# Graph transformer block: edge message passing, linear attention, gated expert feed-forward

A Trainium2 kernel in raw Bass, and a series of changes to it. Each change is traced through the code, then its result is given.

For each layer, GPSIMD gathers source rows of `table` by chunks of 512 edges, the vector engine adds the weighted edge term, and the scalar engine applies Relu into `message`. The tensor engine multiplies each chunk's messages by the one-hot tiles in `oh`, which cover 32 destinations from the chunk's smallest one, and the vector engine's `flush` adds the resulting bank into a window of `aggT`. Edges outside the window carry their destination in `remT` and go through `general`, which runs when `left_i` is 1 and sweeps `NW` windows per chunk. Two dense stages with batch normalisation follow in each layer; linear attention runs beside layer 0, and a gated expert feed-forward closes the block. All order between engines comes from counted semaphores such as `summed`, `window_done`, `flushed`, `slow_add` and `mm1_done`.

## The inputs

The reference program's inputs, by name, type and shape:

~~~text
x: float32 [1250, 512]
src: int32 [40000]
dst: int32 [40000]
edge_weight1: float32 [40000, 1]
L0_gnn_eps: float32 [4]
L0_gnn_We: float32 [4, 1, 512]
L0_gnn_be: float32 [4, 512]
L0_gnn_W1: float32 [4, 512, 512]
L0_gnn_b1: float32 [4, 512]
L0_gnn_gamma: float32 [4, 512]
L0_gnn_beta: float32 [4, 512]
L0_gnn_W2: float32 [4, 512, 512]
L0_gnn_b2: float32 [4, 512]
L0_mix_Wq: float32 [512, 512]
L0_mix_bq: float32 [512]
L0_mix_Wk: float32 [512, 512]
L0_mix_bk: float32 [512]
L0_mix_Wv: float32 [512, 512]
L0_mix_bv: float32 [512]
L0_mix_Wp: float32 [512, 512]
L0_mix_bp: float32 [512]
L0_ffn_Ws: float32 [512, 8]
L0_ffn_bs: float32 [8]
L0_ffn_W1: float32 [8, 512, 256]
L0_ffn_b1: float32 [8, 256]
L0_ffn_W2: float32 [8, 256, 512]
L0_ffn_b2: float32 [8, 512]
~~~

## The kernel

This version passes the check below. Parts that the changes do not touch are left out, as marked.

~~~python
import concourse.bass as bass
from concourse import mybir
from contextlib import ExitStack
def build_gps_block(nc, io, out):
    f32, i32 = mybir.dt.float32, mybir.dt.int32
    ALU, ACT, AX = mybir.AluOpType, mybir.ActivationFunctionType, mybir.AxisListType
    P = 128
    N, D = io["x"].shape
    E = io["src"].shape[0]
    L = io["L0_gnn_W1"].shape[0]
    NE, _, F = io["L0_ffn_W1"].shape
    HD = D // 8
    EPS = 1e-5
    KD = D // P
    KF = F // P
    NT = -(-N // P)
    LAST = N - (NT - 1) * P
    CUT = [(0, 512), (512, 512), (1024, N - 1024)]
    TILES_OF_CUT = [range(0, 4), range(4, 8), range(8, NT)]
    U = 4
    CE = U * P
    NC = -(-E // CE)
    FULL = E // CE
    TAIL = E - FULL * CE
    assert NC == FULL + 1 and 0 < TAIL <= P and FULL % 3 == 0
    ITER = FULL // 3
    WIN = 32
    NW = -(-N // WIN)
    AW = N + WIN + 2
    FAR = 4000.0
    BIG = 8000.0
    SPANS = [(2 * j, 2) for j in range(NT)] + [(2 * NT + j, 1) for j in range(ITER - 2 * NT)]
    PIECES = len(SPANS)
    OUT_TILES = [range(j * NT // (PIECES - NT), (j + 1) * NT // (PIECES - NT)) for j in range(PIECES - NT)]
    def rows(t):
        return LAST if t == NT - 1 else P
    with ExitStack() as ctx:
        def sb(name, shape, dt=f32):
            return ctx.enter_context(nc.sbuf_tensor(name, shape, dt))
        def sem(name):
            return ctx.enter_context(nc.semaphore(name))
        table = nc.dram_tensor("x_table", [N, D], f32).ap()
# ... lines 43 to 47 left out
        ew1 = ring[:, 0:NE * KD * F].rearrange("p (e k f) -> p e k f", e=NE, k=KD)
        onehot = sb("onehot", [P, (FULL * U + 1) * WIN])
        oh = onehot[:, :].rearrange("p (t j) -> p t j", j=WIN)
        ew2 = onehot[:, 0:NE * KF * D].rearrange("p (e k f) -> p e k f", e=NE, k=KF)
        aggT = sb("aggT", [P, KD, AW])
# ... lines 53 to 64 left out
        mix = sb("mix", [P, NT, D])
        edge_rows = mix[0:NC, 0:7, :]
        relT = mix[:, 8, 0:NC * U].rearrange("p (c u) -> p c u", u=U)
        we_bc = sb("we_bc", [P, D])
# ... lines 69 to 84 left out
        ident = sb("ident", [P, P])
        iota_i = sb("iota_i", [P, WIN], i32)
        iota = sb("iota", [P, WIN])
        ones = sb("ones", [P, P])
        pad_i = sb("pad_i", [P, 1], i32)
# ... lines 90 to 99 left out
        ksum = sb("ksum", [P, KD])
        f_oh = sb("f_oh", [P, U, WIN])
        f_rem = sb("f_rem", [P, U])
        ws = sb("ws", [P, KD, NE])
# ... lines 104 to 106 left out
        ps = [ctx.enter_context(nc.psum_tensor(f"ps{i}", [P, 512], f32)) for i in range(8)]
# ... lines 108 to 140 left out
        got = [sem(f"got{k}") for k in range(3)]
        summed = sem("summed")
        relu_done = sem("relu_done")
        window_done = sem("window_done")
# ... lines 145 to 150 left out
        slow_win = sem("slow_win")
        slow_add = sem("slow_add")
        slow_go = sem("slow_go")
        stats_ready = sem("stats_ready")
        qkv_done = sem("qkv_done")
        mix_t = sem("mix_t")
# ... lines 157 to 164 left out
        mix_done = sem("mix_done")
        mm1_done = sem("mm1_done")
        shift_ready = sem("shift_ready")
        z_ready = sem("z_ready")
        mm2_done = sem("mm2_done")
        x_ready = sem("x_ready")
        rowT = sem("rowT")
        staged = sem("staged")
        x2_ready = sem("x2_ready")
        lnT = sem("lnT")
        lnT_out = sem("lnT_out")
        logits_done = sem("logits_done")
        l_exp_in = sem("l_exp_in")
        l_exp = sem("l_exp")
        gate_ready = sem("gate_ready")
        gateT_done = sem("gateT_done")
        gateT_out = sem("gateT_out")
        gb_done = sem("gb_done")
        gb_taken = sem("gb_taken")
        h_done = sem("h_done")
        h_ready = sem("h_ready")
        y_done = sem("y_done")
        y_taken = sem("y_taken")
        block = ctx.enter_context(nc.Block())
        NPAR = L * KD
        @block.sync
        def _(sp):
            sp.wait_ge(pads_ready, 1)
            sp.dma_start(xrow[:, 0:NT - 1, :], io["x"][0:(NT - 1) * P, :].rearrange("(t p) d -> p t d", p=P)).then_inc(x_loaded, 16)
            sp.dma_start(xrow[0:LAST, NT - 1, :], io["x"][(NT - 1) * P:N, :]).then_inc(x_loaded, 16)
            sp.wait_ge(pads_ready, 4)
            for j, name in ((0, "src"), (1, "dst"), (2, "edge_weight1")):
                flat = io[name] if name != "edge_weight1" else io[name].rearrange("e a -> (e a)")
                dst = edge_rows[:, j, :] if name == "edge_weight1" else edge_rows[:, j, :].bitcast(i32)
                sp.dma_start(dst[0:FULL, :], flat[0:FULL * CE].rearrange("(c e) -> c e", e=CE)).then_inc(edges_loaded, 16)
                sp.dma_start(dst[FULL:NC, 0:TAIL], flat[FULL * CE:E].rearrange("(c e) -> c e", c=1)).then_inc(edges_loaded, 16)
            for a, name in enumerate(("b1", "gamma", "beta", "b2")):
                sp.dma_start(params_row[a * NPAR:(a + 1) * NPAR, :],
                             io["L0_gnn_" + name].rearrange("l (c p) -> (l c) p", p=P)).then_inc(small_loaded, 16)
            sp.dma_start(params_row[4 * NPAR:, :], io["L0_ffn_b1"].rearrange("e (c p) -> (e c) p", p=P)).then_inc(small_loaded, 16)
            sp.dma_start(eps_bc[:, :], io["L0_gnn_eps"].rearrange("(a l) -> a l", a=1).to_broadcast([P, L])).then_inc(small_loaded, 16)
            sp.dma_start(be_bc[:, :], io["L0_gnn_be"][0:1, :].to_broadcast([P, D])).then_inc(be_loaded, 16)
            sp.dma_start(we_bc[:, :], io["L0_gnn_We"][0, :, :].to_broadcast([P, D])).then_inc(we_loaded, 16)
            sp.dma_start(wq, io["L0_mix_Wq"].rearrange("(k p) n -> p k n", p=P)).then_inc(mixw_loaded, 16)
            sp.dma_start(wk, io["L0_mix_Wk"].rearrange("(k p) n -> p k n", p=P)).then_inc(mixw_loaded, 16)
            sp.dma_start(wv[:, :, :], io["L0_mix_Wv"].rearrange("(k p) n -> p k n", p=P)).then_inc(mixw_loaded, 16)
            sp.dma_start(qkbias[:, 0:D], io["L0_mix_bq"].rearrange("(a n) -> a n", a=1)).then_inc(mixw_loaded, 16)
            sp.dma_start(qkbias[:, D:], io["L0_mix_bk"].rearrange("(a n) -> a n", a=1)).then_inc(mixw_loaded, 16)
            sp.dma_start(bv_bc, io["L0_mix_bv"].rearrange("(a n) -> a n", a=1).to_broadcast([P, D])).then_inc(mixw_loaded, 16)
            for t in range(NT):
                sp.wait_ge(xp_ready, t + 1)
                sp.dma_start(table[t * P:t * P + rows(t), :], xplus[0:rows(t), t, :]).then_inc(table_stored[t % 2], 16)
            sp.dma_start(bp_bc[:, :], io["L0_mix_bp"].rearrange("(a n) -> a n", a=1).to_broadcast([P, D])).then_inc(bp_loaded, 16)
            sp.wait_ge(qkv_done, 3 * NT)
            sp.dma_start(wp, io["L0_mix_Wp"].rearrange("(k p) n -> p k n", p=P)).then_inc(wp_loaded, 16)
            sp.dma_start(w2[:, :, :], io["L0_gnn_W2"][0].rearrange("(k p) n -> p k n", p=P)).then_inc(w2_loaded, 16)
            for t in range(NT):
                if t == 0:
                    sp.wait_ge(kvblk_ready, 1)
                else:
                    sp.wait_ge(mix_done, t)
                sp.dma_start(xtile[0:rows(t), :], io["x"][t * P:t * P + rows(t), :]).then_inc(xtile_loaded, 16)
            sp.wait_ge(mix_done, NT)
            sp.dma_start(w1[:, :, :], io["L0_gnn_W1"][0].rearrange("(k p) n -> p k n", p=P)).then_inc(w1_loaded, 16)
            with sp.Fori(1, L) as l:
                sp.wait_ge(summed, l * NC)
                sp.dma_start(we_bc[:, :], io["L0_gnn_We"].rearrange("l a d -> (l a) d")[bass.ds(l, 1), :].to_broadcast([P, D])).then_inc(we_loaded, 16)
                sp.dma_start(be_bc[:, :], io["L0_gnn_be"][bass.ds(l, 1), :].to_broadcast([P, D])).then_inc(be_loaded, 16)
                sp.wait_ge(mm1_done, l * 4)
                sp.dma_start(w1[:, :, :], io["L0_gnn_W1"].rearrange("l (k p) n -> p (l k) n", p=P)[:, bass.ds(l * KD, KD), :]).then_inc(w1_loaded, 16)
                sp.wait_ge(mm2_done, l * 12)
                sp.dma_start(w2[:, :, :], io["L0_gnn_W2"].rearrange("l (k p) n -> p (l k) n", p=P)[:, bass.ds(l * KD, KD), :]).then_inc(w2_loaded, 16)
                for t in range(NT):
                    sp.wait_ge(staged, (l - 1) * NT + t + 1)
                    sp.dma_start(table[t * P:t * P + rows(t), :], stage[0:rows(t), t % 2, :]).then_inc(table_stored[t % 2], 16)
            sp.wait_ge(mm1_done, (L - 1) * 4 + 1)
            for e in range(NE):
                sp.dma_start(ew1[:, e, :, :], io["L0_ffn_W1"][e].rearrange("(k p) f -> p k f", p=P)).then_inc(ffn_loaded, 16)
                sp.dma_start(ew2[:, e, :, :], io["L0_ffn_W2"][e].rearrange("(k p) f -> p k f", p=P)).then_inc(ffn_loaded, 16)
            sp.dma_start(b2rows, io["L0_ffn_b2"]).then_inc(b2_loaded, 16)
            sp.dma_start(ws[:, :, :], io["L0_ffn_Ws"].rearrange("(k p) e -> p k e", p=P)).then_inc(b2_loaded, 16)
            sp.dma_start(bs_bc[:, :], io["L0_ffn_bs"].rearrange("(a e) -> a e", a=1).to_broadcast([P, NE])).then_inc(b2_loaded, 16)
            for t in range(NT):
                sp.wait_ge(y_taken, (NE - 1) * NT + t + 1)
                sp.dma_start(out[t * P:t * P + rows(t), :], mix[0:rows(t), t, :]).then_inc(out_stored, 16)
            sp.wait_ge(out_stored, NT * 16)
        @block.gpsimd
        def _(gp):
            gp.memset(xrow[:, NT - 1, :], 0.0).then_inc(pads_ready, 1)
            gp.memset(edge_rows[:, 0, :], 0.0).then_inc(pads_ready, 1)
            gp.memset(edge_rows[:, 1, :].bitcast(i32), int(FAR)).then_inc(pads_ready, 1)
            gp.memset(edge_rows[:, 2, :], 0.0).then_inc(pads_ready, 1)
            gp.memset(ident[:, :], 0.0).then_inc(iota_made, 1)
            gp.memset(ones[:, :], 1.0).then_inc(iota_made, 1)
            gp.iota(iota_i[:, :], [[1, WIN]], base=0, channel_multiplier=0).then_inc(iota_made, 1)
            gp.wait_ge(iota_made, 3)
            gp.affine_select(out=ident[:, :], in_=ident[:, :], compare_op=ALU.not_equal, fill=1.0, base=0,
                             pattern=[[-1, P]], channel_multiplier=1).then_inc(ident_ready, 1)
            def gather(k, u, done):
                gp.indirect_dma_start(out=gathered[:, k, u, :], out_offset=None, in_=table[:, :],
                                      in_offset=bass.IndirectOffsetOnAxis(ap=idx_slot[:, k, u:u + 1], axis=0)
                                      ).then_inc(done, 16)
            def messages(l):
                for b in range(2):
                    gp.wait_ge(table_stored[b], (l + 1) * (NT // 2) * 16)
                gp.wait_ge(idx_ready, l * NC + 3)
                gp.sem_inc(gather_go)
                with gp.Fori(0, ITER) as i:
                    for k in range(3):
                        gp.wait_ge(idx_ready, l * NC + i * 3 + k + 1)
                        gp.sem_inc(gather_go)
                        for u in range(U):
                            gather(k, u, got[k])
                gp.wait_ge(idx_ready, l * NC + FULL + 1)
                gp.sem_inc(gather_go)
                gather(0, 0, got[0])
                left = gp.value_load(left_i[0:1, 0:1], min_val=0, max_val=1)
                with gp.If(left > 0):
                    with gp.Fori(0, NC) as c:
                        gp.wait_ge(slow_idx, l * NC + c + 1)
                        gp.sem_inc(gather_go)
                        for u in range(U):
                            gather(0, u, slow_got)
            gp.wait_ge(prep_done, 1)
            gp.wait_ge(prepT, NT)
            gp.sem_inc(gather_go)
            messages(0)
            with gp.Fori(1, L) as l:
                messages(l)
        @block.vector
        def _(v):
            n = [0]
            def step(ins):
                ins.then_inc(dve, 1)
                n[0] += 1
                v.wait_ge(dve, n[0])
            def root_of_var(mvv, cnt, s):
                step(v.tensor_scalar(sc[:, 0, 0:cnt], mvv, EPS, None, ALU.add))
                v.sem_inc(root_in)
                v.wait_ge(act_root, s)
                step(v.reciprocal(sc[:, 2, 0:cnt], sc[:, 1, 0:cnt]))
                step(v.tensor_tensor(sc[:, 4, 0:cnt], sc[:, 0, 0:cnt], sc[:, 2, 0:cnt], ALU.mult))
                step(v.tensor_tensor(sc[:, 5, 0:cnt], sc[:, 4, 0:cnt], sc[:, 2, 0:cnt], ALU.mult))
                step(v.tensor_scalar(sc[:, 6, 0:cnt], sc[:, 5, 0:cnt], -0.5, 1.5, ALU.mult, ALU.add))
                step(v.tensor_tensor(sc[:, 3, 0:cnt], sc[:, 2, 0:cnt], sc[:, 6, 0:cnt], ALU.mult))
            v.wait_ge(x_loaded, 32)
            for t in range(NT):
                step(v.bn_stats(stats[:, t, :], xrow[:, t, :]))
                step(v.bn_aggr(mv[:, t, :], stats[:, t, :]))
            root_of_var(mv[:, :, 1], NT, 1)
            v.wait_ge(be_loaded, 16)
            for t in range(NT):
                ins = v.tensor_scalar(xrow[:, t, :], xrow[:, t, :], mv[:, t, 0:1], sc[:, 3, t:t + 1], ALU.subtract, ALU.mult)
                ins.then_inc(ln_ready, 1)
                v.wait_ge(ln_ready, t + 1)
                v.tensor_tensor(xplus[:, t, :], xrow[:, t, :], be_bc[:, :], ALU.add).then_inc(xp_ready, 1)
            v.wait_ge(edges_loaded, 96)
            step(v.tensor_copy(edge_rows[:, 3, :], edge_rows[:, 0, :].bitcast(i32)))
            step(v.tensor_copy(edge_rows[:, 4, :], edge_rows[:, 1, :].bitcast(i32)))
            step(v.tensor_reduce(edge_sc[:, 0:1], edge_rows[:, 4, :], AX.X, ALU.min))
            step(v.tensor_scalar(edge_rows[:, 5, :], edge_rows[:, 4, :], edge_sc[:, 0:1], None, ALU.subtract))
            step(v.tensor_scalar(edge_rows[:, 6, :], edge_rows[:, 5, :], float(WIN), BIG, ALU.is_lt, ALU.mult))
            step(v.tensor_tensor(edge_rows[:, 6, :], edge_rows[:, 6, :], edge_rows[:, 4, :], ALU.add))
            step(v.tensor_reduce(edge_sc[:, 1:2], edge_rows[:, 6, :], AX.X, ALU.min))
            v.sem_inc(edges_ready)
            v.wait_ge(iota_made, 3)
            step(v.tensor_copy(iota[:, :], iota_i[:, :]))
            def chunked(m):
                return ps[m][:, 0:U * NC].rearrange("p (u c) -> p c u", u=U)
            v.wait_ge(edgeT, 4)
            step(v.tensor_copy(idxT[:, 0:NC, :], chunked(0)))
            step(v.tensor_copy(idxT[:, NC:NC + 2, :], idxT[:, 1:3, :]))
            v.sem_inc(idxT_ready)
            step(v.tensor_copy(wT[:, :, :], chunked(1)))
            step(v.tensor_copy(relT, chunked(2)))
            step(v.tensor_copy(remT[:, :, :], chunked(3)))
            v.wait_ge(edgeT, 5)
            step(v.tensor_copy(base_i[:, :], ps[4][0:1, 0:NC]))
            step(v.tensor_copy(left_f[:, 0:NC], ps[4][0:1, P:P + NC]))
            step(v.tensor_reduce(left_f[:, NC:NC + 1], left_f[:, 0:NC], AX.X, ALU.min))
            step(v.tensor_scalar(left_i[:, :], left_f[:, NC:NC + 1], FAR, None, ALU.is_lt))
            step(v.tensor_copy(params[:, :], ps[5][:, 0:4 * NPAR + NE * KF]))
            nt1 = FULL * U + 1
            rel = mix[:, 8, 0:nt1].unsqueeze(2).to_broadcast([P, nt1, WIN])
            step(v.tensor_tensor(oh, iota[:, :].unsqueeze(1).to_broadcast([P, nt1, WIN]), rel, ALU.is_equal))
            v.wait_ge(small_loaded, 96)
            step(v.tensor_scalar(eps1[:, :], eps_bc[:, :], 1.0, None, ALU.add))
            step(v.memset(aggT[:, :, N:AW], 0.0))
            v.wait_ge(xnT_ready, NT)
            for k in range(KD):
                step(v.tensor_scalar(aggT[:, k, 0:N], xT[:, k, :], eps1[:, 0:1], None, ALU.mult))
            v.sem_inc(flushed)
            v.sem_inc(flushed)
            v.sem_inc(flushed)
            v.sem_inc(prep_done)
            prep_steps = n[0]
            def add_edges(l, k, c, uses, first, tiles=U):
                v.wait_ge(got[k], uses)
                for u in range(tiles):
                    ins = v.scalar_tensor_tensor(out=gathered[:, k, u, :], in0=we_bc[:, :], scalar=wT[:, bass.ds(c, 1), u:u + 1].rearrange("p a b -> p (a b)"),
                                                 in1=gathered[:, k, u, :], op0=ALU.mult, op1=ALU.add)
                ins.then_inc(summed, 1)
            def flush(l, k, c):
                base = v.value_load(base_i[0:1, bass.ds(c, 1)], min_val=0, max_val=N - 1)
                v.wait_ge(window_done, l * NC + c + 4)
                v.wait_ge(flushed, l * (NC + 1) + 3 + c)
                at = aggT[:, :, bass.ds(base, WIN)]
                v.tensor_tensor(at, ps[k][:, 0:KD * WIN].rearrange("p (a b) -> p a b", a=KD), at, ALU.add).then_inc(flushed, 1)
            GOT0 = ITER * U * 16 + 16
            GOT = ITER * U * 16
            def piece(l, lo, count):
                with v.Fori(lo, lo + count) as i:
                    for k in range(3):
                        c = i * 3 + k
                        add_edges(l, k, c, l * (GOT0 if k == 0 else GOT) + i * (U * 16) + U * 16, 0)
                        flush(l, (k + 1) % 3, c - 2)
# ... lines 381 to 388 left out
                        if j >= NT:
                            beside(j)
                        first = 1 if j == 0 else 0
                        piece(l, lo + first, count - first)
                        if j < NT:
                            beside(j)
                else:
                    piece(l, 1, ITER - 1)
                add_edges(l, 0, FULL, (l + 1) * GOT0, 0, tiles=1)
                for c in range(FULL - 2, NC):
                    flush(l, c % 3, c)
            def general(l):
                left = v.value_load(left_i[0:1, 0:1], min_val=0, max_val=1)
                with v.If(left > 0):
                    with v.Fori(0, NC) as c:
                        v.wait_ge(slow_got, (l * NC + c + 1) * U * 16)
                        for u in range(U):
                            ins = v.scalar_tensor_tensor(out=gathered[:, 0, u, :], in0=we_bc[:, :], scalar=wT[:, bass.ds(c, 1), u:u + 1].rearrange("p a b -> p (a b)"),
                                                         in1=gathered[:, 0, u, :], op0=ALU.mult, op1=ALU.add)
                        ins.then_inc(slow_sum, 1)
                        v.tensor_copy(f_rem[:, :], remT[:, bass.ds(c, 1), :].rearrange("p a u -> p (a u)")).then_inc(slow_add, 1)
                        with v.Fori(0, NW) as w:
                            done = (l * NC + c) * (2 * NW + 1) + w * 2
                            v.wait_ge(slow_add, done + 1)
                            v.tensor_tensor(f_oh[:, :, :], iota[:, :].unsqueeze(1).to_broadcast([P, U, WIN]),
                                            f_rem[:, :].unsqueeze(2).to_broadcast([P, U, WIN]), ALU.is_equal).then_inc(slow_oh, 1)
                            v.wait_ge(slow_oh, (l * NC + c) * NW + w + 1)
                            v.tensor_scalar(f_rem[:, :], f_rem[:, :], float(WIN), None, ALU.subtract).then_inc(slow_add, 1)
                            v.wait_ge(slow_win, (l * NC + c) * NW + w + 1)
                            at = aggT[:, :, bass.ds(w * WIN, WIN)]
                            v.tensor_tensor(at, ps[0][:, 0:KD * WIN].rearrange("p (a b) -> p a b", a=KD), at, ALU.add).then_inc(slow_add, 1)
            def batch_norm(l, base):
                n0 = [0]
                def bstep(ins):
                    ins.then_inc(dve, 1)
                    n0[0] += 1
                    v.wait_ge(dve, base + n0[0])
                bstep(v.tensor_copy(cur[:, :, :], par[:, :, bass.ds(l * KD, KD)]))
                for fo in range(KD):
                    v.wait_ge(mm1_done, l * 4 + fo + 1)
                    for s, (a, w) in enumerate(CUT):
                        bstep(v.bn_stats(stats[:, s, :], ps[2 + 3 * (fo % 2) + s][:, 0:w]))
                    v.sem_inc(stats_ready)
                    bstep(v.bn_aggr(mv[:, fo, :], stats[:, 0:3, :]))
                    bstep(v.tensor_scalar(sc[:, 0, 0:1], mv[:, fo, 1:2], EPS, None, ALU.add))
                    v.sem_inc(root_in)
                    bstep(v.tensor_tensor(sc[:, 7, fo:fo + 1], mv[:, fo, 0:1], cur[:, 0, fo:fo + 1], ALU.add))
                    bstep(v.tensor_tensor(sc[:, 7, fo:fo + 1], cur[:, 0, fo:fo + 1], sc[:, 7, fo:fo + 1], ALU.subtract))
                    v.wait_ge(act_root, l * 4 + fo + 2)
                    bstep(v.reciprocal(sc[:, 2, 0:1], sc[:, 1, 0:1]))
                    bstep(v.scalar_tensor_tensor(out=sc[:, 5, 0:1], in0=sc[:, 0, 0:1], scalar=sc[:, 2, 0:1], in1=sc[:, 2, 0:1], op0=ALU.mult, op1=ALU.mult))
                    bstep(v.tensor_scalar(sc[:, 6, 0:1], sc[:, 5, 0:1], -0.5, 1.5, ALU.mult, ALU.add))
                    bstep(v.scalar_tensor_tensor(out=sc[:, 3, fo:fo + 1], in0=sc[:, 2, 0:1], scalar=sc[:, 6, 0:1], in1=cur[:, 1, fo:fo + 1], op0=ALU.mult, op1=ALU.mult))
                    bstep(v.scalar_tensor_tensor(out=sc[:, 4, fo:fo + 1], in0=sc[:, 7, fo:fo + 1], scalar=sc[:, 3, fo:fo + 1], in1=cur[:, 2, fo:fo + 1], op0=ALU.mult, op1=ALU.add))
                    v.sem_inc(shift_ready)
                return n0[0]
            def attention(j):
                if j < NT:
                    r = rows(j)
                    for m, (bank, shape, dst) in enumerate(((3, None, None), (4, None, None))):
                        v.wait_ge(qkv_done, 3 * j + m + 1)
                        pr = P if m == 0 else r
                        src = ps[bank][0:pr, :]
                        if m == 0 and r < P:
                            src = src.rearrange("p (c n) -> p c n", n=P)[:, :, 0:r]
                        tmp = mixtmp[0:pr, 0, :]
                        o = mix[0:pr, j, :] if m == 0 else mixtmp[0:pr, 1, :]
                        if m == 0 and r < P:
                            tmp = tmp.rearrange("p (c n) -> p c n", n=P)[:, :, 0:r]
                            o = o.rearrange("p (c n) -> p c n", n=P)[:, :, 0:r]
                        if m == 1 and j > 0:
                            v.wait_ge(kv_done, j)
                        v.tensor_scalar(tmp, src, 0.0, None, ALU.min).then_inc(mix_t, 1)
                        v.wait_ge(mix_exp, 2 * j + m + 1)
                        step(v.scalar_tensor_tensor(out=o, in0=src, scalar=0.0, in1=tmp, op0=ALU.max, op1=ALU.add))
                    v.wait_ge(qkv_done, 3 * j + 3)
                    step(v.tensor_tensor(mixtmp[0:r, 2, :], ps[5][0:r, :], bv_bc[0:r, :], ALU.add))
                    v.sem_inc(mix_kv_in)
                    v.wait_ge(kv_done, j + 1)
                    kvp = ps[6][:, :].rearrange("p (a e) -> p a e", e=P)
                    if j == 0:
                        step(v.tensor_copy(kvacc, kvp))
                        step(v.tensor_copy(ksum[:, :], ps[7][:, 0:KD]))
                    else:
                        step(v.tensor_tensor(kvacc, kvp, kvacc, ALU.add))
                        step(v.tensor_tensor(ksum[:, :], ps[7][:, 0:KD], ksum[:, :], ALU.add))
                    v.sem_inc(kv_taken)
                    if j == NT - 1:
                        step(v.memset(kvblk[:, :], 0.0))
                        step(v.memset(ksblk[:, :], 0.0))
                        for h in range(2):
                            q = slice(h * HD, (h + 1) * HD)
                            step(v.tensor_copy(kvblk[q, :].rearrange("p (a e) -> p a e", e=P)[:, :, q], kvacc[q, :, q]))
                            for a in range(KD):
                                step(v.tensor_scalar(ksblk[q, a * P + h * HD:a * P + (h + 1) * HD], ones[q, 0:HD], ksum[q, a:a + 1], None, ALU.mult))
                        v.sem_inc(kvblk_ready)
                else:
                    for t in OUT_TILES[j - NT]:
                        r = rows(t)
                        num, den = ps[3], ps[4]
                        cols = lambda ap: ap.rearrange("p (c n) -> p c n", n=P)[:, :, 0:r]
                        v.wait_ge(nd_done, t + 1)
                        step(v.reciprocal(cols(mixtmp[:, 3, :]), cols(den[:, :])))
                        step(v.tensor_tensor(cols(mix[:, t, :]), cols(num[:, :]), cols(mixtmp[:, 3, :]), ALU.mult))
                        v.sem_inc(att_ready)
                        v.wait_ge(proj_done, t + 1)
                        if t == 0:
                            v.wait_ge(bp_loaded, 16)
                        step(v.tensor_tensor(mix[0:r, t, :], ps[5][0:r, :], bp_bc[0:r, :], ALU.add))
                        v.wait_ge(xtile_loaded, 16 * (t + 1))
                        step(v.tensor_tensor(mix[0:r, t, :], mix[0:r, t, :], xtile[0:r, :], ALU.add))
                        v.sem_inc(mix_done)
            def stage_rows(l):
                v.wait_ge(be_loaded, l * 16 + 16)
                for t in range(NT):
                    r = rows(t)
                    v.wait_ge(rowT, (l - 1) * NT + t + 1)
                    v.wait_ge(table_stored[t % 2], (l * (NT // 2) + t // 2) * 16)
                    v.tensor_tensor(stage[0:r, t % 2, :], ps[t % 2][0:r, :], be_bc[0:r, :], ALU.add).then_inc(staged, 1)
                for k in range(KD):
                    ins = v.tensor_scalar(aggT[:, k, 0:N], xT[:, k, :], eps1[:, bass.ds(l, 1)], None, ALU.mult)
                    ins.then_inc(flushed, 1) if k == KD - 1 else None
            messages(0, attention)
# ... lines 512 to 528 left out
            for t in range(NT):
                r = rows(t)
                if t >= 2:
                    v.wait_ge(lnT, t - 1)
                v.tensor_scalar(stage[0:r, t % 2, :], mix[0:r, t, :], mv[0:r, t, 0:1], sc[0:r, 3, t:t + 1], ALU.subtract, ALU.mult).then_inc(staged, 1)
            v.wait_ge(b2_loaded, 48)
            v.wait_ge(logits_done, NT)
# ... lines 536 to 542 left out
            step(v.tensor_tensor(lgt(0), lgt(0), col(0), ALU.subtract))
            v.sem_inc(l_exp_in)
            v.wait_ge(l_exp, 1)
            step(v.tensor_reduce(sc[:, 1, :], lgt(1), AX.X, ALU.add))
            step(v.reciprocal(sc[:, 2, :], sc[:, 1, :]))
            step(v.tensor_tensor(lgt(1), lgt(1), col(2), ALU.mult))
            step(v.tensor_reduce(sc[:, 3, :], lgt(1), AX.X, ALU.max))
            step(v.tensor_tensor(lgt(2), lgt(1), col(3), ALU.is_equal))
            step(v.tensor_scalar(sc[:, 4, 0:NE], iota[:, 0:NE], -1.0, float(NE), ALU.mult, ALU.add))
            step(v.tensor_tensor(lgt(2), lgt(2), sc[:, 4, 0:NE].unsqueeze(1).to_broadcast([P, NT, NE]), ALU.mult))
            step(v.tensor_reduce(sc[:, 5, :], lgt(2), AX.X, ALU.max))
            step(v.tensor_tensor(lgt(2), lgt(2), col(5), ALU.is_equal))
            step(v.tensor_tensor(lgt(3), lgt(2), col(3), ALU.mult))
            v.sem_inc(gate_ready)
            for t in range(NT):
                r = rows(t)
# ... lines 559 to 564 left out
            for e in range(NE):
                for t in range(NT):
# ... lines 567 to 572 left out
                    v.scalar_tensor_tensor(out=mix[0:r, t, :], in0=ps[t % 2][0:r, :], scalar=lg[0:r, 3, t, e:e + 1],
                                           in1=mix[0:r, t, :], op0=ALU.mult, op1=ALU.add).then_inc(y_taken, 1)
        @block.scalar
        def _(a):
            def root(s, src, dst):
                a.wait_ge(root_in, s)
                a.activation(dst, src, ACT.Sqrt).then_inc(act_root, 1)
# ... lines 580 to 587 left out
            def relu(l, k, c, tiles=U):
                a.wait_ge(summed, l * NC + c + 1)
                a.wait_ge(window_done, l * NC + c + 1)
                a.activation(message[:, k, 0:tiles, :], gathered[:, k, 0:tiles, :], ACT.Relu).then_inc(relu_done, 1)
            def piece(l, lo, count):
                with a.Fori(lo, lo + count) as i:
                    for k in range(3):
                        relu(l, k, i * 3 + k)
                        a.wait_ge(relu_done, l * NC + i * 3 + k + 1)
                        a.activation(idx_slot[:, k, :], idxT[:, bass.ds(i * 3 + k + 3, 1), :].rearrange("p a u -> p (a u)"), ACT.Copy).then_inc(idx_ready, 1)
            def last_chunk(l):
                relu(l, 0, FULL, tiles=1)
                a.wait_ge(relu_done, l * NC + NC)
                a.activation(idx_slot[:, 0, :], idxT[:, 0, :], ACT.Copy).then_inc(idx_ready, 1)
            def general(l):
                left = a.value_load(left_i[0:1, 0:1], min_val=0, max_val=1)
                with a.If(left > 0):
                    with a.Fori(0, NC) as c:
                        a.wait_ge(idx_ready, l * NC + NC + 3)
                        a.activation(idx_slot[:, 0, :], idxT[:, bass.ds(c, 1), :].rearrange("p a u -> p (a u)"), ACT.Copy).then_inc(slow_idx, 1)
                        a.wait_ge(slow_sum, l * NC + c + 1)
                        a.activation(message[:, 0, :, :], gathered[:, 0, :, :], ACT.Relu).then_inc(slow_relu, 1)
                        a.wait_ge(slow_win, (l * NC + c + 1) * NW)
                    a.activation(idx_slot[:, 0, :], idxT[:, 0, :], ACT.Copy)
            def dense(l):
                for fo in range(KD):
                    root(l * 4 + fo + 2, sc[:, 0, 0:1], sc[:, 1, 0:1])
                    a.wait_ge(shift_ready, l * 4 + fo + 1)
                    for s, (lo, w) in enumerate(CUT):
                        a.activation(zT[:, fo, lo:lo + w], ps[2 + 3 * (fo % 2) + s][:, 0:w], ACT.Relu,
                                     bias=sc[:, 4, fo:fo + 1], scale=sc[:, 3, fo:fo + 1]).then_inc(z_ready, 1)
                for s, (lo, w) in enumerate(CUT):
                    for fo in range(KD):
                        g = s * KD + fo
                        a.wait_ge(mm2_done, l * 12 + g + 1)
                        a.activation(xT[:, fo, lo:lo + w], ps[2 + g % 6][:, 0:w], ACT.Relu, bias=cur[:, 3, fo:fo + 1]).then_inc(x_ready, 1)
# ... lines 624 to 658 left out
        def _(pe):
            def mm(o, lhsT, rhs, start, stop):
                return nc.tensor.matmul(o, lhsT, rhs, start=start, stop=stop)
            for _ in range(3):
                pe.sem_inc(window_done)
            pe.wait_ge(ident_ready, 1)
            for t in range(NT):
# ... lines 666 to 673 left out
            for m, row in enumerate((3, 2, 5, 6)):
                for u in range(U):
                    ins = pe.transpose(ps[m][:, u * NC:(u + 1) * NC], edge_rows[:, row, u * P:(u + 1) * P], ident[0:NC, 0:NC])
                ins.then_inc(edgeT, 1)
            pe.transpose(ps[4][0:1, 0:NC], edge_sc[:, 0:1], ident[0:NC, 0:NC])
            pe.transpose(ps[4][0:1, P:P + NC], edge_sc[:, 1:2], ident[0:NC, 0:NC])
            pe.wait_ge(small_loaded, 96)
            npar = 4 * NPAR + NE * KF
            pe.transpose(ps[5][:, 0:npar], params_row[:, :], ident[0:npar, 0:npar]).then_inc(edgeT, 1)
            pe.wait_ge(prep_done, 1)
            def windows(l, k, c, tiles=U):
                pe.wait_ge(relu_done, l * NC + c + 1)
                pe.wait_ge(flushed, l * (NC + 1) + c + 1)
                for q in range(KD):
                    for u in range(tiles):
                        ins = mm(ps[k][:, q * WIN:(q + 1) * WIN], message[:, k, u, q * P:(q + 1) * P],
                                 oh[:, bass.ds(c * U + u, 1), :].rearrange("p a j -> p (a j)"), u == 0, u == tiles - 1)
                ins.then_inc(window_done, 1)
            def piece(l, lo, count):
                with pe.Fori(lo, lo + count) as i:
                    for k in range(3):
                        windows(l, k, i * 3 + k)
            def general(l):
                left = pe.value_load(left_i[0:1, 0:1], min_val=0, max_val=1)
                with pe.If(left > 0):
                    with pe.Fori(0, NC) as c:
                        pe.wait_ge(slow_relu, l * NC + c + 1)
                        pe.sem_inc(slow_go)
                        with pe.Fori(0, NW) as w:
                            pe.wait_ge(slow_oh, (l * NC + c) * NW + w + 1)
                            for q in range(KD):
                                for u in range(U):
                                    ins = mm(ps[0][:, q * WIN:(q + 1) * WIN], message[:, 0, u, q * P:(q + 1) * P], f_oh[:, u, :], u == 0, u == U - 1)
                            ins.then_inc(slow_win, 1)
                    pe.wait_ge(slow_add, (l + 1) * NC * (2 * NW + 1))
            def attention(j):
                if j < NT:
                    r = rows(j)
                    cols = slice(j * P, j * P + r)
                    if j == 0:
                        pe.wait_ge(mixw_loaded, 96)
                    if j > 0:
                        pe.wait_ge(mix_kv_in, j)
                    for c in range(KD):
                        for k in range(KD):
                            mm(ps[3][:, c * P:c * P + r], wq[:, k, c * P:(c + 1) * P], xT[:, k, cols], k == 0, False)
                        ins = mm(ps[3][:, c * P:c * P + r], qkbias[:, c * P:(c + 1) * P], ones[0:1, 0:r], False, True)
                    ins.then_inc(qkv_done, 1)
                    for k in range(KD):
                        mm(ps[4][0:r, :], xT[:, k, cols], wk[:, k, :], k == 0, False)
                    mm(ps[4][0:r, :], ones[0:1, 0:r], qkbias[:, D:], False, True).then_inc(qkv_done, 1)
                    for k in range(KD):
                        ins = mm(ps[5][0:r, :], xT[:, k, cols], wv[:, k, :], k == 0, k == KD - 1)
                    ins.then_inc(qkv_done, 1)
                else:
                    if j == NT:
                        pe.wait_ge(kvblk_ready, 1)
                        pe.wait_ge(wp_loaded, 16)
                    for t in OUT_TILES[j - NT]:
                        r = rows(t)
                        if t > 0:
                            pe.wait_ge(mix_done, t)
                        for bank, blk in ((3, kvblk), (4, ksblk)):
                            for c in range(KD):
                                ins = mm(ps[bank][:, c * P:c * P + r], blk[:, c * P:(c + 1) * P], mix[:, t, c * P:c * P + r], True, True)
                        ins.then_inc(nd_done, 1)
                        pe.wait_ge(att_ready, t + 1)
                        for k in range(KD):
                            ins = mm(ps[5][0:r, :], mix[:, t, k * P:k * P + r], wp[:, k, :], k == 0, k == KD - 1)
                        ins.then_inc(proj_done, 1)
            def key_value(j):
                r = rows(j)
                pe.wait_ge(mix_kv_in, j + 1)
                if j > 0:
                    pe.wait_ge(kv_taken, j)
                for c in range(KD):
                    mm(ps[6][:, c * P:(c + 1) * P], mixtmp[0:r, 1, c * P:(c + 1) * P], mixtmp[0:r, 2, c * P:(c + 1) * P], True, True)
                    ins = mm(ps[7][:, c:c + 1], mixtmp[0:r, 1, c * P:(c + 1) * P], ones[0:r, 0:1], True, True)
                ins.then_inc(kv_done, 1)
            def dense(l):
                pe.wait_ge(flushed, (l + 1) * (NC + 1) + 2)
                pe.wait_ge(w1_loaded, l * 16 + 16)
                for fo in range(KD):
                    if fo >= 2:
                        pe.wait_ge(z_ready, l * 12 + 3 * (fo - 1))
                    for k in range(KD):
                        for s, (lo, w) in enumerate(CUT):
                            ins = mm(ps[2 + 3 * (fo % 2) + s][:, 0:w], w1[:, k, fo * P:(fo + 1) * P], aggT[:, k, lo:lo + w], k == 0, k == KD - 1)
                    ins.then_inc(mm1_done, 1)
                pe.wait_ge(z_ready, (l + 1) * 12)
                pe.wait_ge(w2_loaded, l * 16 + 16)
# ... lines 765 to 775 left out
            def rows_of(l, s):
                pe.wait_ge(x_ready, l * 12 + (s + 1) * KD)
                for t in TILES_OF_CUT[s]:
                    r = rows(t)
                    if t >= 2:
                        free_rows(l, t)
                    for c in range(KD):
                        ins = pe.transpose(ps[t % 2][0:r, c * P:(c + 1) * P], xT[:, c, t * P:t * P + r], ident[:, :])
                    ins.then_inc(rowT, 1)
            def free_rows(l, t):
                if last[0]:
                    pe.wait_ge(x2_ready, t - 1)
                else:
                    pe.wait_ge(staged, l * NT + t - 1)
# ... lines 790 to 823 left out
            def hidden(e):
                for f in range(KF):
                    for s, (lo, w) in enumerate(CUT):
                        if e > 0:
                            pe.wait_ge(h_ready, (e - 1) * 6 + f * 3 + s + 1)
                    for k in range(KD):
                        for s, (lo, w) in enumerate(CUT):
                            ins = mm(ps[2 + f * 3 + s][:, 0:w], ew1[:, e, k, f * P:(f + 1) * P], zT[:, k, lo:lo + w], k == 0, k == KD - 1)
                            if k == KD - 1:
                                ins.then_inc(h_done, 1)
# ... lines 834 to 862 left out
def kernel(**inputs):
# ... lines 864 to 869 left out
    for name in inputs:
        a = _np.ascontiguousarray(inputs[name])
        arrays[f"in_{name}"] = a
        io[name] = nc.dram_tensor(f"in_{name}", a.shape, _mybir.dt.from_np(a.dtype), kind="ExternalInput").ap()
    shape = inputs["x"].shape
    out = nc.dram_tensor("out_0", shape, _mybir.dt.float32, kind="ExternalOutput").ap()
    build_gps_block(nc, io, out)
    r = _run(nc, [arrays], core_ids=[0])
    return r.results[0]["out_0"]
~~~

## The check

Each version is built for the chip and then run in the instruction-level simulator with its race detector on. The run must end, and the outputs must be finite and agree with the reference within bounds. A version can fail by a data race (a PSUM bank conflict among them), a semaphore race, a deadlock, NaN or inf, wrong values, a read of memory that it has not written, or a refusal by the build. The simulator fills memory that was never written with NaN and refuses most reads of bytes that still belong to an earlier tile.

## Change 1, to the kernel above

~~~diff
--- before.py
+++ after.py
@@ -227,10 +227,9 @@
             sp.wait_ge(mix_done, NT)
             sp.dma_start(w1[:, :, :], io["L0_gnn_W1"][0].rearrange("(k p) n -> p k n", p=P)).then_inc(w1_loaded, 16)
             with sp.Fori(1, L) as l:
-                sp.wait_ge(summed, l * NC)
+                sp.wait_ge(mm1_done, l * KD)
                 sp.dma_start(we_bc[:, :], io["L0_gnn_We"].rearrange("l a d -> (l a) d")[bass.ds(l, 1), :].to_broadcast([P, D])).then_inc(we_loaded, 16)
                 sp.dma_start(be_bc[:, :], io["L0_gnn_be"][bass.ds(l, 1), :].to_broadcast([P, D])).then_inc(be_loaded, 16)
-                sp.wait_ge(mm1_done, l * 4)
                 sp.dma_start(w1[:, :, :], io["L0_gnn_W1"].rearrange("l (k p) n -> p (l k) n", p=P)[:, bass.ds(l * KD, KD), :]).then_inc(w1_loaded, 16)
                 sp.wait_ge(mm2_done, l * 12)
                 sp.dma_start(w2[:, :, :], io["L0_gnn_W2"].rearrange("l (k p) n -> p (l k) n", p=P)[:, bass.ds(l * KD, KD), :]).then_inc(w2_loaded, 16)
@@ -323,7 +322,7 @@
             step(v.tensor_copy(edge_rows[:, 4, :], edge_rows[:, 1, :].bitcast(i32)))
             step(v.tensor_reduce(edge_sc[:, 0:1], edge_rows[:, 4, :], AX.X, ALU.min))
             step(v.tensor_scalar(edge_rows[:, 5, :], edge_rows[:, 4, :], edge_sc[:, 0:1], None, ALU.subtract))
-            step(v.tensor_scalar(edge_rows[:, 6, :], edge_rows[:, 5, :], float(WIN), BIG, ALU.is_lt, ALU.mult))
+            step(v.tensor_scalar(edge_rows[:, 6, :], edge_rows[:, 5, :], 16.0, BIG, ALU.is_lt, ALU.mult))
             step(v.tensor_tensor(edge_rows[:, 6, :], edge_rows[:, 6, :], edge_rows[:, 4, :], ALU.add))
             step(v.tensor_reduce(edge_sc[:, 1:2], edge_rows[:, 6, :], AX.X, ALU.min))
             v.sem_inc(edges_ready)
@@ -347,6 +346,7 @@
             nt1 = FULL * U + 1
             rel = mix[:, 8, 0:nt1].unsqueeze(2).to_broadcast([P, nt1, WIN])
             step(v.tensor_tensor(oh, iota[:, :].unsqueeze(1).to_broadcast([P, nt1, WIN]), rel, ALU.is_equal))
+            step(v.memset(oh[:, :, 16:32], 0.0))
             v.wait_ge(small_loaded, 96)
             step(v.tensor_scalar(eps1[:, :], eps_bc[:, :], 1.0, None, ALU.add))
             step(v.memset(aggT[:, :, N:AW], 0.0))
@@ -356,6 +356,7 @@
             v.sem_inc(flushed)
             v.sem_inc(flushed)
             v.sem_inc(flushed)
+            v.sem_inc(slow_add)
             v.sem_inc(prep_done)
             prep_steps = n[0]
             def add_edges(l, k, c, uses, first, tiles=U):
@@ -406,10 +407,11 @@
                             ins = v.scalar_tensor_tensor(out=gathered[:, 0, u, :], in0=we_bc[:, :], scalar=wT[:, bass.ds(c, 1), u:u + 1].rearrange("p a b -> p (a b)"),
                                                          in1=gathered[:, 0, u, :], op0=ALU.mult, op1=ALU.add)
                         ins.then_inc(slow_sum, 1)
+                        v.wait_ge(slow_add, (l * NC + c) * (2 * NW + 1) + 1)
                         v.tensor_copy(f_rem[:, :], remT[:, bass.ds(c, 1), :].rearrange("p a u -> p (a u)")).then_inc(slow_add, 1)
                         with v.Fori(0, NW) as w:
                             done = (l * NC + c) * (2 * NW + 1) + w * 2
-                            v.wait_ge(slow_add, done + 1)
+                            v.wait_ge(slow_add, done + 2)
                             v.tensor_tensor(f_oh[:, :, :], iota[:, :].unsqueeze(1).to_broadcast([P, U, WIN]),
                                             f_rem[:, :].unsqueeze(2).to_broadcast([P, U, WIN]), ALU.is_equal).then_inc(slow_oh, 1)
                             v.wait_ge(slow_oh, (l * NC + c) * NW + w + 1)
@@ -705,7 +707,7 @@
                                 for u in range(U):
                                     ins = mm(ps[0][:, q * WIN:(q + 1) * WIN], message[:, 0, u, q * P:(q + 1) * P], f_oh[:, u, :], u == 0, u == U - 1)
                             ins.then_inc(slow_win, 1)
-                    pe.wait_ge(slow_add, (l + 1) * NC * (2 * NW + 1))
+                    pe.wait_ge(slow_add, (l + 1) * NC * (2 * NW + 1) + 1)
             def attention(j):
                 if j < NT:
                     r = rows(j)
~~~

The change reloads `we_bc` and `be_bc` after `mm1_done`, narrows the fast window to 16 columns, and gives `slow_add` a starting increment with its waits raised. Two things are to be checked: whether every `slow_add` wait covers the `f_rem` and `aggT` writes it guards, and whether each edge dropped from `oh` reaches `aggT` exactly once through `remT` and `general`.

Preparation now adds 1 to `slow_add`, and each slow chunk adds `2 * NW + 1`: one for the `f_rem` copy and two per trip of `w`. The count ahead of chunk `c` is therefore `(l * NC + c) * (2 * NW + 1) + 1`, exactly what the new wait before the copy asks for, so the previous chunk's last subtraction and last `aggT` add are complete. `done + 2` needs the copy on trip 0 and both increments of the preceding trip after that. The tensor engine's closing wait, raised by 1, needs the layer's last add.

An edge at offset 0 to 15 keeps its column in `oh`, and row 6 holds its destination plus 8000. A third cut that fits a 512-column bank means `N` is no more than 1536, so 47 subtractions of 32 never bring that value under 32. An edge at offset 16 or more has no column left in `oh`. Its row 6 is the bare destination, which sets `left_i` and matches in exactly one of the `NW` trips.

The moved reloads wait for `mm1_done`, which `dense` reaches only after `flushed` counts all `NC` flushes and after the closing `slow_add` wait of `general`, so the reads of `we_bc` on both paths are over.

Verdict: it passes the check.

Result: the version passed the check.

## Change 2, to the kernel above

~~~diff
--- before.py
+++ after.py
@@ -227,10 +227,9 @@
             sp.wait_ge(mix_done, NT)
             sp.dma_start(w1[:, :, :], io["L0_gnn_W1"][0].rearrange("(k p) n -> p k n", p=P)).then_inc(w1_loaded, 16)
             with sp.Fori(1, L) as l:
-                sp.wait_ge(summed, l * NC)
+                sp.wait_ge(mm1_done, l * KD)
                 sp.dma_start(we_bc[:, :], io["L0_gnn_We"].rearrange("l a d -> (l a) d")[bass.ds(l, 1), :].to_broadcast([P, D])).then_inc(we_loaded, 16)
                 sp.dma_start(be_bc[:, :], io["L0_gnn_be"][bass.ds(l, 1), :].to_broadcast([P, D])).then_inc(be_loaded, 16)
-                sp.wait_ge(mm1_done, l * 4)
                 sp.dma_start(w1[:, :, :], io["L0_gnn_W1"].rearrange("l (k p) n -> p (l k) n", p=P)[:, bass.ds(l * KD, KD), :]).then_inc(w1_loaded, 16)
                 sp.wait_ge(mm2_done, l * 12)
                 sp.dma_start(w2[:, :, :], io["L0_gnn_W2"].rearrange("l (k p) n -> p (l k) n", p=P)[:, bass.ds(l * KD, KD), :]).then_inc(w2_loaded, 16)
~~~

The change makes the sync engine's reloads of `we_bc` and `be_bc` wait for `mm1_done` at `l * KD` instead of `summed`, with the `w1` reload under that same wait. Two things are to be checked: whether `mm1_done` at that count follows every read of the old `we_bc`, `be_bc` and `w1`, and whether no step before that count needs the reloaded rows.

`mm1_done` gains one per `fo`, `KD` per layer, so `l * KD` is the end of the first matmul stage of layer `l - 1`. That stage starts after `flushed` reaches `l * (NC + 1) + 2`, which is 3 initial increments, `NC + 1` for each earlier layer and `NC` flushes. Each flush follows its chunk's `window_done`, `relu_done` and `summed`, hence its reads of `we_bc`; on the slow path, the tensor engine's `general` ends on the full `slow_add` count. `be_bc` was read by the preparation adds, for which the sync engine waited on `xp_ready`, by the attention adds under its other name `bp_bc`, for which the sync engine waited on `mix_done`, or by `stage_rows(l - 1)`, whose later `flushed` increment is in that sum. The Trainium skill, in "TensorE: Matmul & The Clock Gate", has matmuls complete in program order, so `w1` is also free.

The stage reaching that count waits for `flushed`, for `w1_loaded` at `l * 16` and for `z_ready`. `z_ready` rests on `batch_norm`, which reads `params` values. `stage_rows(l)` is what waits for the new `be_bc`, and its `rowT` follows `x_ready` of layer `l - 1`. Nothing the reload waits for needs the reloaded rows.

Verdict: it passes the check.

Result: the version passed the check.

## Change 3, on top of change 2

~~~diff
--- before.py
+++ after.py
@@ -322,7 +322,7 @@
             step(v.tensor_copy(edge_rows[:, 4, :], edge_rows[:, 1, :].bitcast(i32)))
             step(v.tensor_reduce(edge_sc[:, 0:1], edge_rows[:, 4, :], AX.X, ALU.min))
             step(v.tensor_scalar(edge_rows[:, 5, :], edge_rows[:, 4, :], edge_sc[:, 0:1], None, ALU.subtract))
-            step(v.tensor_scalar(edge_rows[:, 6, :], edge_rows[:, 5, :], float(WIN), BIG, ALU.is_lt, ALU.mult))
+            step(v.tensor_scalar(edge_rows[:, 6, :], edge_rows[:, 5, :], 16.0, BIG, ALU.is_lt, ALU.mult))
             step(v.tensor_tensor(edge_rows[:, 6, :], edge_rows[:, 6, :], edge_rows[:, 4, :], ALU.add))
             step(v.tensor_reduce(edge_sc[:, 1:2], edge_rows[:, 6, :], AX.X, ALU.min))
             v.sem_inc(edges_ready)
@@ -346,6 +346,7 @@
             nt1 = FULL * U + 1
             rel = mix[:, 8, 0:nt1].unsqueeze(2).to_broadcast([P, nt1, WIN])
             step(v.tensor_tensor(oh, iota[:, :].unsqueeze(1).to_broadcast([P, nt1, WIN]), rel, ALU.is_equal))
+            step(v.memset(oh[:, :, 16:32], 0.0))
             v.wait_ge(small_loaded, 96)
             step(v.tensor_scalar(eps1[:, :], eps_bc[:, :], 1.0, None, ALU.add))
             step(v.memset(aggT[:, :, N:AW], 0.0))
@@ -355,6 +356,7 @@
             v.sem_inc(flushed)
             v.sem_inc(flushed)
             v.sem_inc(flushed)
+            v.sem_inc(slow_add)
             v.sem_inc(prep_done)
             prep_steps = n[0]
             def add_edges(l, k, c, uses, first, tiles=U):
~~~

The change lowers the leftover threshold to 16, clears columns 16 to 31 of `oh`, and increments `slow_add` once during preparation. Two things are to be checked: whether the `slow_add` waits in the vector and tensor engines' `general` functions still imply that the guarded `f_rem` and `aggT` writes have finished, and whether each edge cleared from `oh` is added exactly once through `remT`.

Preparation leaves `slow_add` at 1, while the `slow_add` waits in these two `general` functions still count from 0, as in the version it starts from. In layer 0, chunk 0, the `tensor_copy` into `f_rem` supplies the second increment. Trip 0 has `done` equal to 0 and waits for `slow_add` at `done + 1`, which is 1, already met by preparation. The `is_equal` compare then reads `f_rem` with nothing confirming the copy's write: `slow_got` was waited for before the copy, and `slow_oh` and `slow_win` come after the compare. The Trainium skill, in "VectorE: DVE Perf Modes", says the drain after each operation does not make a read after a write on this engine safe, and no vector operation stands between the copy and the compare, so a chip is exposed too.

The tensor engine's closing wait at `(l + 1) * NC * (2 * NW + 1)` is likewise met one increment early, before the layer's last `aggT` add. That is reached only after every chunk, so the first trip's race comes first.

The edge split itself agrees: offsets 0 to 15 stay in `oh`, and offsets from 16 keep their destination in row 6, match one trip through `remT` and set `left_i`. Such an edge therefore sends the vector engine into the branch where `f_rem` is read unordered.

Verdict: it fails with a data race.

Result: the version failed with a data race.

~~~text
RaceCondition: Single-core race (core 0)
READ(f_rem) without proper synchronization with prior op WRITE(f_rem) which is DVE instruction #591, but this READ is only synchronized with DVE instructions through #585.
Prior Instruction I-3146 : DVE TensorCopy out=[dt.float32@f_rem_set:[[4, 128], [1, 4]]] in=[dt.float32@remT_set:R[DVE_tmp_3147][[316, 128], [1, 4]]]  update:S[slow_add]++1
Current Instruction I-3163 : DVE TensorTensor wait:S[slow_add]>=R[DVE_tmp_3160] out=[dt.float32@f_oh_set:[[128, 128], [1, 128]]] in=[dt.float32@iota_set:[[32, 128], [0, 4], [1, 32]], dt.float32@f_rem_set:[[4, 128], [1, 4], [0, 32]]] op=AluOpType.is_equal  update:S[slow_oh]++1
~~~
